# A change to a kernel

A Trainium2 kernel in raw Bass. Each change is traced through the code before it is run; then its result is given, and at the end why.

## The inputs

From the reference program:

~~~python
kernel_name = 'mk_vit_tower_d4_tok_img1024_r4_58a3f1'
~~~

The reference program's inputs, by name, type and shape:

~~~text
x: float32 [16, 3, 96, 96]
L0_tok_W: float32 [256, 768]
L0_tok_b: float32 [256]
L0_attn_A: float32 [256, 256]
L0_attn_B: float32 [256, 256]
L0_attn_C: float32 [256, 256]
L0_attn_gamma: float32 [256]
L0_attn_beta: float32 [256]
L0_ffn_rms_w: float32 [256]
L0_ffn_gate_w: float32 [8, 256]
L0_ffn_W1: float32 [8, 256, 1024]
L0_ffn_b1: float32 [8, 1024]
L0_ffn_W2: float32 [8, 1024, 256]
L0_ffn_b2: float32 [8, 256]
L1_attn_W_in: float32 [256, 512]
L1_attn_W_x: float32 [256, 288]
L1_attn_W_dt: float32 [256, 256]
L1_attn_b_dt: float32 [256]
L1_attn_A_log: float32 [256, 16]
L1_attn_D_param: float32 [256]
L1_attn_W_out: float32 [256, 256]
L1_attn_ln_g: float32 [256]
L1_attn_ln_b: float32 [256]
L1_ffn_gate_W: float32 [256, 4]
L1_ffn_gate_b: float32 [4]
L1_ffn_W1: float32 [4, 256, 256]
L1_ffn_b1: float32 [4, 256]
L1_ffn_g1: float32 [4, 256]
L1_ffn_be1: float32 [4, 256]
L1_ffn_W2: float32 [4, 256, 256]
L1_ffn_b2: float32 [4, 256]
L1_ffn_g2: float32 [4, 256]
L1_ffn_be2: float32 [4, 256]
L2_attn_w_up: float32 [1024, 256]
L2_attn_b_up: float32 [1024]
L2_attn_conv_w: float32 [512, 1, 4]
L2_attn_conv_b: float32 [512]
L2_attn_skip: float32 [512]
L2_attn_w_f: float32 [128, 4, 4]
L2_attn_w_i: float32 [128, 4, 4]
L2_attn_w_h: float32 [128, 4, 4]
L2_attn_w_down: float32 [256, 512]
L2_attn_b_down: float32 [256]
L2_ffn_gate_w: float32 [8, 256]
L2_ffn_w1: float32 [8, 256, 704]
L2_ffn_w2: float32 [8, 704, 256]
L2_ffn_w3: float32 [8, 256, 704]
L2_ffn_sw1: float32 [256, 384]
L2_ffn_sw2: float32 [384, 256]
L2_ffn_sw3: float32 [256, 384]
L3_attn_nu_log: float32 [128]
L3_attn_theta_log: float32 [128]
L3_attn_gamma_log: float32 [128]
L3_attn_B_re: float32 [128, 256]
L3_attn_B_im: float32 [128, 256]
L3_attn_C_re: float32 [256, 128]
L3_attn_C_im: float32 [256, 128]
L3_attn_D: float32 [256, 256]
L3_ffn_sg: float32 [704, 256]
L3_ffn_su: float32 [704, 256]
L3_ffn_sd: float32 [256, 704]
L3_ffn_rg: float32 [7, 704, 256]
L3_ffn_ru: float32 [7, 704, 256]
L3_ffn_rd: float32 [7, 256, 704]
L3_ffn_wr: float32 [7, 256]
L3_ffn_rb: float32 [7]
~~~

## The kernel

This version passes the check below. Parts that the changes do not touch are left out, as marked.

~~~python
from contextlib import ExitStack
import numpy as np
import concourse.bass as bass
from concourse import mybir
F32 = mybir.dt.float32
BF16 = mybir.dt.bfloat16
I32 = mybir.dt.int32
U32 = mybir.dt.uint32
ALU = mybir.AluOpType
ACT = mybir.ActivationFunctionType
AX = mybir.AxisListType
NB, L = 16, 36
T = NB * L
D = 256
KD = D // 128
TT = 96
NT = T // TT
TH = T // 2
E = 8
# ... lines 20 to 23 left out
INNER = 512
KI = INNER // 128
# ... lines 26 to 29 left out
PATCH_K = 768 // 128
# ... lines 31 to 44 left out
LN_EPS, RMS_EPS = 1e-5, 1e-6
# ... lines 46 to 62 left out
GATES = {"ffn0": 0, "ffn1": 1, "ffn2": 2, "ffn3": 3}
def tower(nc, patches, w_tok, w_rnn, w_moe0, b2_moe0, w_in, w_x, w_dt, w_out, w_l1, be2_l1, w_up, w_gates, w_down,
# ... lines 65 to 67 left out
    with ctx:
# ... lines 69 to 71 left out
        def sem(name):
            if name not in sems:
                sems[name] = ctx.enter_context(nc.semaphore(name))
            return sems[name]
        PS = ctx.enter_context(nc.psum_tensor("PS", [128, 8, 512], F32))
        def CM(d, h):
            return PS[:, 2 * h + d, 0:TH]
        def TM(j, n=1):
            return PS[0:TT, 4 + j // 2, (j % 2) * D:(j % 2 + n) * D]
        H = sb("H", [TT, NT, D])
        XH = sb("XH", [TT, NT, D])
        XT = sb("XT", [128, KD, T])
        TMP = sb("TMP", [TT, NT, D])
# ... lines 85 to 88 left out
        rowv = sb("rowv", [TT, NROW_BC])
# ... lines 90 to 93 left out
        mv = sb("mv", [TT, NT, 2])
        rs = sb("rs", [TT, NT, 6])
        rs_i = sb("rs_i", [TT, NT], I32)
        wrnn_s = sb("wrnn_s", [128, 3, KD, D])
# ... lines 98 to 106 left out
        combT = sb("combT", [E, T])
# ... lines 108 to 158 left out
        patch_s = part(0, PATCH_K, T)
        wtok_s = part(PATCH_K * T, PATCH_K, D)
        HN = part(PATCH_K * (T + D), KD, T)
        o_ = PATCH_K * (T + D) + KD * T
        A_p = part(o_, 3 * KD * D // 2).bitcast(BF16).rearrange("p (i k d) -> p i k d", i=3, k=KD)
        A_rest = part(o_ + 3 * KD * D // 2, KD, D)
        h_p = part(o_ + 5 * KD * D // 2, 3 * KD * NB // 2).bitcast(BF16).rearrange("p (i k b l) -> p i k b l", i=3, k=KD, l=1)
        h_rest = part(o_ + 5 * KD * D // 2 + 3 * KD * NB // 2, KD, NB)
        bias_f = [part(PATCH_K * (T + D) + (KD + 4 + 4 * i) * T, NROW - NROW_BC)[0:3] for i in range(4)]
# ... lines 168 to 182 left out
        U2 = KI * T
        wup_s = part(0, KD, 2 * INNER)
        wg_s = part(2 * 2 * INNER, 3, KI, 128)
        wdn_s = part(2 * 2 * INNER + 3 * KI * 128, KI, D)
        o2 = 2 * 2 * INNER + 3 * KI * 128 + KI * D
        xm = part(o2, KI, T)
        zz = part(o2 + U2, KI, T)
        ac = part(o2 + 2 * U2, KI, T)
        df = part(o2 + 3 * U2, KI, T)
        hsig = part(o2 + 4 * U2, KI, T)
        fi = part(o2 + 5 * U2, KI, 2, T)
        cosT, sinT, ncosg, cosg, sing = (sb(n, [128, L]) for n in ("cosT", "sinT", "nsinT", "cosg", "sing"))
        nsinT = ncosg
        lam = sb("lam", [128, T])
        lru_c = sb("lru_c", [128, 12])
# ... lines 198 to 209 left out
        def over_blocks(eng, nb, emit):
            emit(0, 0, 0)
            with eng.Fori(0, (nb - 1) // 2) as i:
# ... lines 213 to 218 left out
        def inner(x):
            return x.rearrange("p (b l) -> p b l", l=L)[:, :, 1:L]
        def row(name, w=D, i=0):
            return rowv[:, ROW[name] + i * w:ROW[name] + (i + 1) * w]
        @block.sync
        def _(sp):
# ... lines 225 to 232 stand in the diff
            load(rowv[:, :], rows[:, 0:NROW_BC].to_broadcast([TT, NROW_BC]), "const")
            load(bias_f[0], rows[:, NROW_BC:NROW].to_broadcast([3, NROW - NROW_BC]), "const")
            load(gatew[:, :, :, :], gate_w, "const")
            load(wrnn_s[:, :, :, :], w_rnn, "rnn")
            load(b20_s[:, :], b2_moe0, "rnn")
            load(win_s[:, :, :], w_in, "l1a")
            load(wx_s[:, :, :], w_x, "l1a")
            load(wdt_s[:, :, :], w_dt, "l1a")
            load(wout_s[:, :, :], w_out, "l1a")
            load(wl1_s[:, :, :, :, :], w_l1, "l1f")
            load(be2_s[:, :], be2_l1, "l1f")
            load(wsh[:, 0:SH2], w_sh2, "sh2")
            load(wlru_s[:, :, :], w_lru[:, 0:4], "lru")
            load(wlruD_s[:, :, :], w_lru[:, 4:6], "lru")
# ... lines 247 to 249 left out
            def expert_blocks(name, w):
                s = STAGE[name]
                nb, at = NBLK[name], BLK0[name]
                def expert_of(b):
                    return sp.value_load(eid[0:1, bass.ds(b, 1)], min_val=0, max_val=NEXP[name] - 1)
                def half(e, p, x):
                    o_ = sum(HLEN[name][:x])
                    n_ = HLEN[name][x]
                    src = w[bass.ds(e, 1), :, o_:o_ + n_].rearrange("e p n -> (e p) n")
                    sp.dma_start(wbuf[p][:, o_:o_ + n_], src).then_inc(sem(f"w{p}{x}"), 16)
                def rows_in(b, p):
                    sp.dma_start(xslot[p], x_slots[bass.ds(SB * b, SB), :]).then_inc(sem(f"x{p}"), 16)
                def rows_out(b, p):
                    sp.wait_ge(sem("y_sb"), b + (at + 1 + 2))
                    sp.dma_start(y_slots[bass.ds(SB * b, SB), :], y_s[p]).then_inc(sem(f"y{p}"), 16)
# ... lines 265 to 293 left out
            with sp.Fori(1, NS // 4) as i:
                for n in range(4):
                    sp.wait_ge(sem("dbx_done"), 4 * i + (n - 3))
                    sp.dma_start(bcB[:, n], bc_scratch[bass.ds(4 * i + n, 1), :].to_broadcast([128, T]))\
                        .then_inc(sem(f"B{n}"), 16)
                    sp.wait_ge(sem("hc_done"), 4 * i + (n - 1))
                    sp.dma_start(bcC[:, n], bc_scratch[bass.ds(4 * i + (NS + n), 1), :].to_broadcast([128, T]))\
# ... lines 301 to 309 left out
            for j in range(NT):
                sp.wait_ge(sem("out_tile"), j + 1)
                sp.dma_start(out_v[:, j], H[:, j]).then_inc(sem("stored"), 16)
            sp.wait_ge(sem("stored"), 16 * NT)
        @block.tensor
        def _(pe):
            def mm(out_, l, r, start=True, stop=True):
                return nc.tensor.matmul(out_, l, r, start=start, stop=stop, skip_group_check=True)
# ... lines 318 to 334 left out
            def ranks(name):
# ... lines 336 to 338 left out
                mm(PS[0:TT, 3, 128:128 + E * NT], tri[:, 1, :], mv_).then_inc(sem("ranks"), 1)
            def routed(name):
# ... lines 341 to 366 left out
                def down(b, p, x):
# ... lines 368 to 372 left out
                    for c in range(n_c):
                        rows_ = min(128, HU[name][x] - 128 * c)
                        last = mm(PS[:, 4 + p, 0:D], hid_b[x][0:rows_, SB * c:SB * (c + 1)],
# ... lines 376 to 387 left out
                with pe.Fori(0, (nb - 2) // 2) as i:
# ... lines 389 to 394 left out
            def residual_tiles(n_acc, halves):
                for j in range(3 * halves[0], 3 * halves[-1] + 3):
                    if j % 3 == 0:
                        pe.wait_ge(sem("yt_ready"), 2 * (n_acc - 1) + 1 + j // 3)
                    for d in range(KD):
                        last = nc.tensor.transpose(PS[0:TT, 4 + j // 2, (j % 2) * D + 128 * d:(j % 2) * D + 128 * (d + 1)],
                                                   YT[:, d, tsl(j)], ident[:, :])
                    last.then_inc(sem("tm_ready"), 1)
            def shared(name, widths, halves=(0, 1)):
# ... lines 404 to 406 left out
                def up(h, c):
# ... lines 408 to 410 left out
                    for v_ in range(2):
                        for k in range(KD):
                            o_ = (v_ * KD + k) * f + 128 * c
                            last = mm(PS[:, 4 + 2 * (i % 2) + v_, 0:TH], wsh[:, o_:o_ + 128], XT[:, k, hsl(h)],
                                      k == 0, k == KD - 1)
                    last.then_inc(sem("sup"), 1)
                def down(h, c):
# ... lines 418 to 421 left out
                    for d in range(KD):
                        o_ = 2 * KD * f + D * c + 128 * d
                        last = mm(PS[:, d, 0:TH], wsh[0:widths[c], o_:o_ + 128], shid[0:widths[c], i % 2, :],
# ... lines 425 to 430 left out
                        up(*b_)
                    down(*a_)
                residual_tiles(STAGE[name], halves)
            def token_products(name, tiles_of, n_k, rhs, pre=None):
                s = SUB[name]
                for j in range(NT):
# ... lines 437 to 448 stand in the diff
            pe.wait_ge(sem("xt_ready"), 2)
            for m in range(KD):
                for lh in range(2):
                    for k in range(KD):
                        xv = XT[:, k, :].rearrange("p (b l) -> p l b", l=L)[:, 18 * lh:18 * (lh + 1), :]
                        last = mm(PS[:, 4 + 2 * lh + m, 0:TH], wrnn_s[:, 1, k, 128 * m:128 * (m + 1)], xv, k == 0, False)
            last.then_inc(sem("rnn_x"), 1)
            HNv = HN[:, :, :].rearrange("p k (b l) -> p k b l", l=L)
            def rnn_step(lh, at, t):
                for i, (what, parts_of_a) in enumerate((("rnn_h", 3), ("rnn_h2", 2), ("rnn_h3", 1))):
                    pe.wait_ge(sem(what), t)
                    for a_ in range(parts_of_a):
                        for m in range(KD):
                            for k in range(KD):
                                last = mm(PS[:, 4 + 2 * lh + m, bass.ds(at, NB)], A_p[:, a_, k, 128 * m:128 * (m + 1)],
                                          h_p[:, i, k, :, 0], False, False)
                return last
            pe.wait_ge(sem("A_split"), 1)
            with pe.Fori(1, 18) as t:
                rnn_step(0, t * NB, t).then_inc(sem("rnn_z"), 1)
            with pe.Fori(18, 36) as t:
                rnn_step(1, t * NB - 18 * NB, t).then_inc(sem("rnn_z"), 1)
            pe.wait_ge(sem("rnn_h"), L)
            token_products("attn0", lambda k, j: HN[:, k, tsl(j)], KD, lambda k: wrnn_s[:, 2, k, :])
# ... lines 473 to 479 left out
            last.then_inc(sem("combT_psum"), 1)
            pe.wait_ge(sem("combT_ready"), 1)
            for j in range(NT):
                mm(TM(j), combT[:, tsl(j)], b20_s[:, :]).then_inc(sem("tm_ready"), 1)
# ... lines 484 to 488 left out
            for m in range(2 * KD):
                for h in range(2):
                    for k in range(KD):
                        last = mm(PS[:, 4 + 2 * (m % 2) + h, 0:TH], win_s[:, k, 128 * m:128 * (m + 1)], XT[:, k, hsl(h)],
# ... lines 493 to 496 left out
            for h in range(2):
                for k in range(KD):
                    last = mm(PS[0:2 * NS, h, 0:TH], wx_s[:, k, D:D + 2 * NS], xs[:, k, hsl(h)], k == 0, k == KD - 1)
            last.then_inc(sem("bc_psum"), 1)
            pe.wait_ge(sem("xz_read"), 4)
            for m in range(KD):
                for h in range(2):
                    for k in range(KD):
                        last = mm(PS[:, 4 + 2 * h + m, 0:TH], wx_s[:, k, 128 * m:128 * (m + 1)], xs[:, k, hsl(h)],
# ... lines 506 to 508 left out
            for m in range(KD):
                for h in range(2):
                    for k in range(KD):
                        last = mm(PS[:, 4 + 2 * h + m, 0:TH], wdt_s[:, k, 128 * m:128 * (m + 1)], dr[:, k, hsl(h)],
# ... lines 513 to 516 left out
            for h in range(2):
                for d in range(KD):
                    mm(CM(d, h), diagD[:, d, :], xs[:, d, hsl(h)], True, False)
            pe.sem_inc(sem("hc_read"), 2)
            with pe.Fori(0, NS // 2) as i:
                for n in range(2):
                    pe.wait_ge(sem("hc_done"), 2 * i + (n + 3))
                    for h in range(2):
                        for d in range(KD):
                            last = mm(CM(d, h), ident[:, :], hC[:, n, d, hsl(h)], False, False)
                    last.then_inc(sem("hc_read"), 1)
            pe.wait_ge(sem("ys_ready"), 1)
            token_products("attn1", lambda k, j: ys[:, k, tsl(j)], KD, lambda k: wout_s[:, k, :])
            transpose_x("ffn1")
            gate_logits("ffn1")
            def first_products(e):
                for q in range(NT // 2):
                    if e:
                        pe.wait_ge(sem("e1_n1"), 3 * (e - 1) + q + 1)
                    for j in (2 * q, 2 * q + 1):
                        z = PS[0:TT, q, (j % 2) * D:(j % 2 + 1) * D]
                        mm(z, ones3[:, :], bias_p[:, e * D:(e + 1) * D], True, False)
                        for k in range(KD):
                            last = mm(z, XT[:, k, tsl(j)], wl1_s[:, 0, e, k, :], False, k == KD - 1)
                    last.then_inc(sem("e1_z1"), 1)
            def n1_transposes(e):
                for q in range(NT // 2):
                    i = 3 * e + q
                    pe.wait_ge(sem("e1_n1"), i + 1)
                    if i >= 2:
                        pe.wait_ge(sem("e1_h"), i - 1)
# ... lines 548 to 552 left out
            def second_products(e):
                for q in range(NT // 2):
                    pe.wait_ge(sem("e1_h"), 3 * e + q + 1)
                    if e:
                        pe.wait_ge(sem("e1_u"), 3 * (e - 1) + q + 1)
                    for j in (2 * q, 2 * q + 1):
                        z = PS[0:TT, 4 + q, (j % 2) * D:(j % 2 + 1) * D]
                        mm(z, ones3[:, :], bias_p[:, (E1 + e) * D:(E1 + e + 1) * D], True, False)
                        for k in range(KD):
                            last = mm(z, n1T[:, k, tsl(j)], wl1_s[:, 1, e, k, :], False, k == KD - 1)
# ... lines 563 to 569 stand in the diff
                last.then_inc(sem("combT_psum"), 1)
# ... lines 571 to 584 stand in the diff
                    n1_transposes(e)
            transpose_x("attn2")
            pe.wait_ge(sem("ld_l2a"), 48)
            pe.wait_ge(sem("xt_ready"), 2 * SUB["attn2"] + 2)
            for m in range(2 * KI):
                if m >= 4:
                    pe.wait_ge(sem("up_read"), m - 3)
                for h in range(2):
                    for k in range(KD):
                        last = mm(PS[:, 2 * (m % 4) + h, 0:TH], wup_s[:, k, 128 * m:128 * (m + 1)], XT[:, k, hsl(h)],
                                  k == 0, k == KD - 1)
                last.then_inc(sem("up_psum"), 1)
            pe.wait_ge(sem("up_read"), 2 * KI)
            for m in range(KI):
                pe.wait_ge(sem("ac_ready"), m + 1)
                for g in (2, 0, 1):
                    if m >= 1:
                        pe.wait_ge(sem("hidden_read" if g == 2 else "gates_read"), m)
# ... lines 603 to 614 stand in the diff
            pe.wait_ge(sem("ld_sh2"), 16)
            shared("ffn2", [128] * CS)
            pe.wait_ge(sem("side_added"), 2)
            routed("ffn2")
            transpose_x("attn3")
            pe.wait_ge(sem("ld_lru"), 32)
            pe.wait_ge(sem("xt_ready"), 2 * SUB["attn3"] + 2)
            for v in range(2):
                for h in range(2):
                    for k in range(KD):
                        last = mm(PS[:, 4 + 2 * v + h, 0:TH], wlru_s[:, v, 128 * k:128 * (k + 1)], XT[:, k, hsl(h)],
# ... lines 626 to 628 left out
            for j in range(NT):
                mm(TM(j), lt[8][:, tsl(j)], wlru_s[:, 2, :], True, False)
                mm(TM(j), lt[9][:, tsl(j)], wlru_s[:, 3, :], False, False)
                for k in range(KD):
                    last = mm(TM(j), XT[:, k, tsl(j)], wlruD_s[:, k, :], False, k == KD - 1)
                last.then_inc(sem("tm_ready"), 1)
# ... lines 635 to 644 left out
        def _(act):
            def xt_copy(name, scale=None):
                s = SUB[name]
                for h in range(2):
                    act.wait_ge(sem("xt_psum"), 2 * s + h + 1)
                    if scale is None:
                        nc.scalar.activation(XT[:, :, TH * h:TH * (h + 1)], PS[:, 2 * h:2 * h + 2, 0:TH], ACT.Copy)\
                            .then_inc(sem("xt_ready"), 1)
                    else:
                        for d in range(KD):
                            last = nc.scalar.activation(XT[:, d, TH * h:TH * (h + 1)], CM(d, h), ACT.Copy,
                                                        scale=col(scale, d))
                        last.then_inc(sem("xt_ready"), 1)
            def gate_exp(name, with_comb):
                g = GATES[name]
                act.wait_ge(sem("gate_shifted"), g + 1)
                nc.scalar.activation(ge[:, :, :], gl[:, :, :], ACT.Exp).then_inc(sem("gate_exp"), 1)
                if with_comb:
                    act.wait_ge(sem("combT_psum"), g + 1)
                    nc.scalar.activation(combT[:, :].rearrange("p (h t) -> p h t", h=2), PS[0:E, 0:2, 0:TH], ACT.Copy)\
                        .then_inc(sem("combT_ready"), 1)
            def routed(name):
                at, nb = BLK0[name], NBLK[name]
                two_in = name != "ffn0"
                def x_copy(b, p):
                    act.wait_ge(sem("xt_t"), b + (at + 1))
                    if two_in:
                        nc.scalar.activation(xbT[p], PS[:, 6 + p, 0:KD * SB].rearrange("p (k s) -> p k s", k=KD), ACT.Copy)\
                            .then_inc(sem("xbT"), 1)
                    else:
                        for d in range(KD):
                            last = nc.scalar.activation(xbT[p][:, d, :], PS[:, 6 + p, SB * d:SB * (d + 1)], ACT.Copy,
# ... lines 677 to 689 left out
                def y_copy(b, hb, p):
                    act.wait_ge(sem("downd"), 2 * b + (2 * at + 2))
                    act.wait_ge(sem(f"y{p}"), 16 * hb + 16 * (USE0[name][p] + 1))
                    nc.scalar.activation(y_s[p], PS[:, 4 + p, 0:D], ACT.Copy).then_inc(sem("y_sb"), 1)
# ... lines 694 to 702 left out
                with act.Fori(0, (nb - 2) // 2) as i:
# ... lines 704 to 709 left out
            def shared(name, steps, halves=(0, 1)):
                for i in range(SHN[name] + steps * halves[0], SHN[name] + steps * (halves[-1] + 1)):
# ... lines 712 to 714 left out
                    nc.scalar.activation(sact[:, i % 2, :], PS[:, 4 + 2 * (i % 2), 0:TH], ACT.Silu).then_inc(sem("ssilu"), 1)
                    if (i - SHN[name]) % steps == steps - 1:
                        h = (i - SHN[name]) // steps
                        act.wait_ge(sem("sdown"), i + 1)
                        nc.scalar.activation(YT[:, :, TH * h:TH * (h + 1)], PS[:, 0:2, 0:TH], ACT.Copy)\
                            .then_inc(sem("yt_ready"), 1)
            act.wait_ge(sem("ld_const"), 16 * 6)
            nc.scalar.activation(lru_c[:, 0:1], col("nu"), ACT.Exp).then_inc(sem("lru_a"), 1)
            nc.scalar.activation(lru_c[:, 2:3], col("theta"), ACT.Exp).then_inc(sem("lru_a"), 1)
# ... lines 724 to 732 stand in the diff
            nc.scalar.activation(h_p[:, 0], PS[:, 4:6, 0:NB], ACT.Tanh).then_inc(sem("rnn_h1"), 1)
            nc.scalar.activation(HNv[:, :, :, 0:1], PS[:, 4:6, 0:NB], ACT.Tanh).then_inc(sem("rnn_h"), 1)
            with act.Fori(1, 18) as t:
                act.wait_ge(sem("rnn_z"), t)
                act.wait_ge(sem("rnn_x"), 1)
                nc.scalar.activation(h_p[:, 0], PS[:, 4:6, bass.ds(t * NB, NB)], ACT.Tanh).then_inc(sem("rnn_h1"), 1)
                nc.scalar.activation(HNv[:, :, :, bass.ds(t, 1)], PS[:, 4:6, bass.ds(t * NB, NB)], ACT.Tanh)\
                    .then_inc(sem("rnn_h"), 1)
            with act.Fori(18, 36) as t:
                act.wait_ge(sem("rnn_z"), t)
                act.wait_ge(sem("rnn_x"), 1)
# ... lines 744 to 749 stand in the diff
            act.sem_inc(sem("y0"), 16)
            act.sem_inc(sem("y1"), 16)
            routed("ffn0")
            xt_copy("attn1")
            for m in range(4):
                act.wait_ge(sem("xz_psum"), m + 1)
                b = 4 + 2 * (m % 2)
                dst = xs[:, m, :] if m < 2 else zs[:, m - 2, :]
                nc.scalar.activation(dst.rearrange("p (h t) -> p h t", h=2), PS[:, b:b + 2, 0:TH],
                                     ACT.Copy if m < 2 else ACT.Silu).then_inc(sem("xz_read"), 1)
            act.wait_ge(sem("bc_psum"), 1)
            for h in range(2):
                nc.scalar.activation(bc_s[0:2 * NS, TH * h:TH * (h + 1)], PS[0:2 * NS, h, 0:TH], ACT.Copy)\
                    .then_inc(sem("bc_rows"), 1)
            act.wait_ge(sem("dr_psum"), 1)
            for h in range(2):
                nc.scalar.activation(dr[:, :, TH * h:TH * (h + 1)], PS[:, 4 + 2 * h:6 + 2 * h, 0:TH], ACT.Copy)\
                    .then_inc(sem("dr_ready"), 1)
            act.wait_ge(sem("dt_psum"), 1)
            for m in range(KD):
                nc.scalar.activation(hs_[:, 1, m].rearrange("p (h t) -> p h t", h=2), PS[:, 4 + m:8:2, 0:TH], ACT.Abs,
# ... lines 771 to 779 left out
            with act.Fori(0, NS // 2) as i:
                for n in range(2):
                    act.wait_ge(sem("scan_done"), 2 * i + (n + 1))
                    for d in range(KD):
                        act.wait_ge(sem("delta_ready"), 1)
                        last = nc.scalar.activation(inner(dA[:, n, d, :]), inner(dl[:, d, :]), ACT.Exp,
                                                    scale=A_s[:, d, bass.ds(2 * i + n, 1)])
# ... lines 787 to 792 stand in the diff
                    for j in range(NT):
                        if e:
                            act.wait_ge(sem("e1_t"), 3 * e)
                        ins = nc.scalar.activation(n1[0:TT, j, :], PS[0:TT, j // 2, (j % 2) * D:(j % 2 + 1) * D],
                                                   ACT.Identity, bias=nmr1[:, j:j + 1], scale=r1[:, j:j + 1])
                        if j % 2:
                            ins.then_inc(sem("e1_n1"), 1)
                    for q in range(NT // 2):
                        i = 3 * e + q
                        act.wait_ge(sem("e1_t"), i + 1)
                        if e:
                            act.wait_ge(sem("e1_z2"), 3 * e)
                        for d in range(KD):
                            last = nc.scalar.activation(n1T[:, d, 2 * TT * q:2 * TT * (q + 1)],
# ... lines 807 to 816 stand in the diff
                    for j in range(NT):
                        if f >= 2:
                            act.wait_ge(sem("e1_add"), 3 * (f - 2) + j // 2 + 1)
                        ins = nc.scalar.activation(eu[0:TT, f % 2, j, :], PS[0:TT, 4 + j // 2, (j % 2) * D:(j % 2 + 1) * D],
                                                   ACT.Identity, bias=nmr2[:, j:j + 1], scale=r2[:, j:j + 1])
                        if j % 2:
                            ins.then_inc(sem("e1_u"), 1)
            xt_copy("attn2")
            for m in range(2 * KI):
                act.wait_ge(sem("up_psum"), m + 1)
                b = 2 * (m % 4)
                dst = xm[:, m, :] if m < KI else zz[:, m - KI, :]
                nc.scalar.activation(dst.rearrange("p (h t) -> p h t", h=2), PS[:, b:b + 2, 0:TH],
                                     ACT.Identity if m < KI else ACT.Silu, bias=col("b_up", m)).then_inc(sem("up_read"), 1)
            for m in range(KI):
# ... lines 832 to 835 left out
            for m in range(KI):
                act.wait_ge(sem("gates_psum"), m + 1)
                nc.scalar.activation(two(df[:, m, :]), PS[:, 4:6, 0:TH], ACT.Copy).then_inc(sem("hidden_read"), 1)
                for g in range(2):
                    nc.scalar.activation(two(fi[:, m, g]), PS[:, 2 * g:2 * g + 2, 0:TH], ACT.Abs)\
# ... lines 841 to 843 left out
            for m in range(KI):
                act.wait_ge(sem("g_exp"), m + 1)
                nc.scalar.activation(fi[:, m], fi[:, m], ACT.Ln, bias=1.0).then_inc(sem("g_ln"), 1)
            for m in range(KI):
# ... lines 848 to 850 left out
                for g, sign in ((0, 1.0), (1, -1.0)):
                    nc.scalar.activation(fi[:, m, g], xm[:, m, :], ACT.Sigmoid, scale=sign).then_inc(sem("sig"), 1)
# ... lines 853 to 863 left out
        def _(pool):
# ... lines 865 to 868 left out
            pool.wait_ge(sem("ld_const"), 16 * 6)
# ... lines 870 to 875 left out
            step(g.tensor_tensor(rest, bf, hi, ALU.subtract), 2)
            step(g.tensor_copy(mid, rest), 3)
            step(g.tensor_tensor(rest, rest, mid, ALU.subtract), 4)
# ... lines 879 to 883 left out
            def dispatch(name, choices):
# ... lines 885 to 888 left out
                for k in range(choices):
                    for j in range(NT):
                        pool.indirect_dma_start(x_slots, bass.IndirectOffsetOnAxis(ap=posu[:, k, j:j + 1], axis=0),
                                                XH[:, j, :], None).then_inc(sem("scattered"), 16)
            def collect(name, choices):
# ... lines 894 to 897 left out
                for j in range(NT):
                    for k in range(choices):
                        pool.indirect_dma_start(Yg[0:TT, k, j * D:(j + 1) * D], None, y_slots[0:SB * NBLK[name], :],
                                                bass.IndirectOffsetOnAxis(ap=posu[:, k, j:j + 1], axis=0))\
                            .then_inc(sem(f"row{k}{j}"), 16)
# ... lines 903 to 919 left out
            for m in range(KI):
                pool.wait_ge(sem("g_ln"), m + 1)
                nc.gpsimd.tensor_tensor(fi[:, m, 0], fi[:, m, 0], fi[:, m, 1], ALU.subtract).then_inc(sem("ln_diff"), 1)
            for m in range(KI):
                pool.wait_ge(sem("h2_gate"), m + 1)
                nc.gpsimd.tensor_tensor(xm[:, m, :], df[:, m, :], zz[:, m, :], ALU.mult).then_inc(sem("h2_ready"), 1)
# ... lines 926 to 930 left out
        def _(dve):
            v = nc.vector
            chain = [0]
            def link(ins):
                chain[0] += 1
                ins.then_inc(sem("dve_step"), 1)
                dve.wait_ge(sem("dve_step"), chain[0])
            def mark(ins):
                chain[0] += 1
                ins.then_inc(sem("dve_step"), 1)
            def join():
                dve.wait_ge(sem("dve_step"), chain[0])
            def tile_in(before, j):
                dve.wait_ge(sem("tm_ready"), before + 2 * (j // 2) + 2)
            def rsqrt(dst, var, eps):
                x, y, a = rs[:, :, 0], rs[:, :, 1], rs[:, :, 2]
                link(v.tensor_scalar(x, var, eps, None, ALU.add))
                link(v.tensor_scalar(rs_i[:, :], rs[:, :, 0].bitcast(I32), 1, None, ALU.logical_shift_right))
                link(v.tensor_scalar(y.bitcast(I32), rs_i[:, :], -1.0, 1597463007.0, ALU.mult, ALU.add))
                for n in range(3):
                    link(v.tensor_tensor(a, y, y, ALU.mult))
                    link(v.scalar_tensor_tensor(a, a, -0.5, x, ALU.mult, ALU.mult))
                    link(v.scalar_tensor_tensor(dst if n == 2 else y, a, 1.5, y, ALU.add, ALU.mult))
# ... lines 954 to 957 left out
            def all_stats(x):
                join()
                for j in range(NT):
                    mark(v.bn_stats(stats[:, j, :], x[:, j, :]))
                join()
                for j in range(NT):
                    mark(v.bn_aggr(mv[:, j, :], stats[:, j, :]))
            RSTD = rs[:, :, 3]
# ... lines 966 to 969 left out
            def layer_norm_h():
                join()
                rsqrt(RSTD, mv[:, :, 1], LN_EPS)
                norm_to_xh()
# ... lines 974 to 1007 left out
            def weights(name, second, over_chosen, with_comb):
                g = GATES[name]
                dve.wait_ge(sem("gate_exp"), g + 1)
                dve.wait_ge(sem("masks"), STAGE[name] + 1) if name in STAGE else None
                mkt = mks[:, :, :].rearrange("p e j -> p j e")
                link(v.tensor_tensor(gk[:, :, :], mkt, ge[:, :, :], ALU.mult))
                link(v.tensor_reduce(gs[:, :], (gk if over_chosen else ge)[:, :, :], AX.X, ALU.add))
                link(v.reciprocal(gs[:, :], gs[:, :]))
                if with_comb:
                    v.tensor_tensor(comb[:, :, :], gk[:, :, :], gs[:, :, None].to_broadcast([TT, NT, E]), ALU.mult)\
                        .then_inc(sem("comb_ready"), 1)
                if name in STAGE:
                    if with_comb:
                        dve.wait_ge(sem("comb_ready"), g + 1)
                    for k in range(2 if second else 1):
                        link(v.tensor_tensor(gk[:, :, :], msk[:, k].rearrange("p e j -> p j e"), ge[:, :, :], ALU.mult))
                        link(v.tensor_reduce(wgt[:, k, :], gk[:, :, :], AX.X, ALU.add))
                        link(v.tensor_tensor(wgt[:, k, :], wgt[:, k, :], gs[:, :], ALU.mult))
            def places(name, second):
# ... lines 1027 to 1041 left out
                mark(v.tensor_tensor(excl, incl, n_, ALU.subtract))
                mark(v.tensor_tensor(pre[:, :, :], pre[:, :, :], cnt[:, :, :], ALU.subtract))
                join()
                mark(v.tensor_reduce(eid_s[:, :], eid_f[:, :, :], AX.X, ALU.add))
                mark(v.tensor_tensor(pre[:, :, :], pre[:, :, :], ej(PS[0:TT, 3, 64:64 + E * NT]), ALU.add))
                join()
# ... lines 1048 to 1052 left out
                join()
                for k in range(nk):
                    mark(v.tensor_reduce(pos[:, k, :], posf[:, k].rearrange("p e j -> p j e"), AX.X, ALU.add))
                join()
                v.tensor_copy(posu[:, 0:nk, :], pos[:, 0:nk, :]).then_inc(sem("pos_ready"), 1)
            def side_tiles(tm0, n, tiles=range(NT)):
                for j in tiles:
                    if len(tiles) == NT:
                        tile_in(tm0, j)
                    else:
                        dve.wait_ge(sem("tm_ready"), tm0 + tiles[-1] + 1)
                    ins = v.tensor_tensor(H[:, j, :], H[:, j, :], TM(j), ALU.add)
# ... lines 1065 to 1068 left out
                join()
                dve.wait_ge(sem("side_added"), n)
            def shared(name, steps, halves=(0, 1)):
                for i in range(SHN[name] + steps * halves[0], SHN[name] + steps * (halves[-1] + 1)):
# ... lines 1073 to 1078 left out
                    v.tensor_tensor(shid[:, i % 2, :], sact[:, i % 2, :], PS[:, 5 + 2 * (i % 2), 0:TH], ALU.mult)\
# ... lines 1080 to 1091 left out
                over_blocks(dve, nb, emit)
            def collect_tile(name, j, choices, uses):
                for k in range(choices):
                    dve.wait_ge(sem(f"row{k}{j}"), 16 * uses[k])
                    link(v.scalar_tensor_tensor(H[:, j, :], Yg[0:TT, k, j * D:(j + 1) * D], wgt[:, k, j:j + 1],
                                                H[:, j, :], ALU.mult, ALU.add))
            def collect(name, choices, uses):
# ... lines 1099 to 1104 stand in the diff
            link(v.tensor_copy(c_(4), c_(2)))
            link(v.tensor_scalar(lru_c[:, 8:10], lru_c[:, 4:6], float(1 / (2 * np.pi)), ROUND_MAGIC, ALU.mult, ALU.add))
            link(v.tensor_scalar(lru_c[:, 8:10], lru_c[:, 8:10], -ROUND_MAGIC, None, ALU.add))
            link(v.scalar_tensor_tensor(lru_c[:, 4:6], lru_c[:, 8:10], -TWO_PI_HI, lru_c[:, 4:6], ALU.mult, ALU.add))
            link(v.scalar_tensor_tensor(lru_c[:, 4:6], lru_c[:, 8:10], -TWO_PI_LO, lru_c[:, 4:6], ALU.mult, ALU.add))
            v.tensor_scalar(lru_c[:, 6:8], lru_c[:, 4:6], -3.1415925, 3.1415925, ALU.max, ALU.min)\
                .then_inc(sem("lru_reduced"), 1)
            mark(v.memset(cosT[:, 0:1], 1.0))
            mark(v.memset(sinT[:, 0:1], 0.0))
            join()
            dve.wait_ge(sem("lru_sc"), 2)
            n = 1
            while n < L - 1:
                w = min(n, L - 1 - n)
                cr, si = cosT[:, n:n + 1], sinT[:, n:n + 1]
                C1, S1 = cosT[:, 1:1 + w], sinT[:, 1:1 + w]
                C2, S2 = cosT[:, n + 1:n + 1 + w], sinT[:, n + 1:n + 1 + w]
                mark(v.tensor_scalar(cosg[:, 0:w], S1, si, None, ALU.mult))
                mark(v.tensor_scalar(sing[:, 0:w], S1, cr, None, ALU.mult))
                join()
                mark(v.scalar_tensor_tensor(C2, C1, cr, cosg[:, 0:w], ALU.mult, ALU.subtract))
                mark(v.scalar_tensor_tensor(S2, C1, si, sing[:, 0:w], ALU.mult, ALU.add))
                join()
                n += w
            mark(v.tensor_scalar(cosg[:, :], cosT[:, :], c_(3), None, ALU.mult))
            mark(v.tensor_scalar(sing[:, :], sinT[:, :], c_(3), None, ALU.mult))
            mark(v.tensor_scalar(nsinT[:, :], sinT[:, :], -1.0, None, ALU.mult))
# ... lines 1132 to 1173 stand in the diff
            link(v.tensor_tensor(rs[:, :, 4], RSTD, RSTD, ALU.mult))
            link(v.tensor_tensor(rs[:, :, 4], rs[:, :, 4], mv[:, :, 1], ALU.mult))
            rsqrt(rs[:, :, 5], rs[:, :, 4], RMS_EPS)
            link(v.tensor_tensor(RSTD, RSTD, rs[:, :, 5], ALU.mult))
            norm_to_xh()
            gates("ffn0", False, False)
            places("ffn0", False)
            weights("ffn0", False, False, True)
            side_tiles(2 * NT, 1)
            collect("ffn0", 1, (1, 0))
            def residual(tm0):
                for q in range(NT // 2):
                    dve.wait_ge(sem("tm_ready"), tm0 + 2 * q + 2)
                    hp = H[:, 2 * q:2 * q + 2, :]
                    mark(v.tensor_tensor(hp, hp, TM(2 * q, 2).rearrange("p (j d) -> p j d", d=D), ALU.add))
                all_stats(H)
            layer_norm_h()
# ... lines 1191 to 1193 left out
            join()
            dve.sem_inc(sem("diag_ready"), 1)
            mark(v.memset(dA[:, :, :, :].rearrange("p n k (b l) -> p (n k b) l", l=L)[:, :, 0:1], 0.0))
            dve.wait_ge(sem("dt_abs"), KD)
            for m in range(KD):
                mark(v.tensor_scalar(dr[:, m, :].rearrange("p (h t) -> p h t", h=2), PS[:, 4 + m:8:2, 0:TH],
# ... lines 1200 to 1204 left out
            link(v.scalar_tensor_tensor(ee, u, 1.0, ee, ALU.subtract, ALU.subtract))
            link(v.scalar_tensor_tensor(dl[:, :, :], dr[:, :, :], 0.0, ee, ALU.max, ALU.subtract))
# ... lines 1207 to 1228 left out
            with dve.Fori(0, NS // 4 - 1) as i:
# ... lines 1230 to 1237 left out
            link(v.tensor_tensor(ys[:, :, 0:TH], PS[:, 0:2, 0:TH], zs[:, :, 0:TH], ALU.mult))
            v.tensor_tensor(ys[:, :, TH:T], PS[:, 2:4, 0:TH], zs[:, :, TH:T], ALU.mult).then_inc(sem("ys_ready"), 1)
            normed_residual(3 * NT, "ln_g", "ln_b")
            layer_norm_h()
            gates("ffn1", True, True, "gate_b1")
            def add_pairs(e, stats_too=False):
                for q in range(NT // 2):
                    dve.wait_ge(sem("e1_ug"), 3 * e + q + 1)
                    dve.wait_ge(sem("e1_add"), 3 * (e - 1) + q + 1) if e else None
                    hp = H[:, 2 * q:2 * q + 2, :]
                    v.tensor_tensor(hp, hp, eu[0:TT, e % 2, 2 * q:2 * q + 2, :], ALU.add).then_inc(sem("e1_add"), 1)
                    if stats_too:
                        dve.wait_ge(sem("e1_add"), 3 * e + q + 1)
                        for j in (2 * q, 2 * q + 1):
                            tile_stats(H[:, j, :], j)
            def product_norm(ready, e, bank, scale, shift, done, weight=None):
# ... lines 1254 to 1256 left out
                join()
                for j in range(NT):
                    mark(v.bn_aggr(mv[:, j, :], stats[:, j, :]))
                join()
                rsqrt(scale[:, :], mv[:, :, 1], LN_EPS)
                if weight is not None:
                    link(v.tensor_tensor(scale[:, :], scale[:, :], weight, ALU.mult))
# ... lines 1264 to 1274 stand in the diff
                    join()
                    for q in range(NT // 2):
                        dve.wait_ge(sem("tm_ready"), 4 * NT + 2 * q + 2)
                        hp = H[:, 2 * q:2 * q + 2, :]
                        v.tensor_tensor(hp, hp, TM(2 * q, 2).rearrange("p (j d) -> p j d", d=D), ALU.add)\
                            .then_inc(sem("be2_added"), 1)
                    dve.wait_ge(sem("be2_added"), 3)
# ... lines 1282 to 1287 left out
            layer_norm_h()
            for j in range(NT):
                mark(v.tensor_tensor(H[:, j, :], H[:, j, :], row("b_down"), ALU.add))
            for m in range(KI):
                dve.wait_ge(sem("up_read"), m + 1)
                link(v.tensor_scalar(df[:, m, :], xm[:, m, :], col("conv_w", 4 * m + 3), col("conv_b", m), ALU.mult, ALU.add))
                for back in range(1, 4):
                    xv = xm[:, m, :].rearrange("p (b l) -> p b l", l=L)[:, :, 0:L - back]
                    dv = df[:, m, :].rearrange("p (b l) -> p b l", l=L)[:, :, back:L]
# ... lines 1297 to 1303 left out
            for m in range(KI):
                dve.wait_ge(sem("g_abs"), 2 * m + 2)
                link(v.tensor_scalar(two(xm[:, m, :]), PS[:, 2:4, 0:TH], 0.0, None, ALU.min))
                v.scalar_tensor_tensor(two(xm[:, m, :]), PS[:, 0:2, 0:TH], 0.0, two(xm[:, m, :]), ALU.min,
                                       ALU.subtract).then_inc(sem("gates_read"), 1)
            for m in range(KI):
                dve.wait_ge(sem("ln_diff"), m + 1)
                dve.wait_ge(sem("gates_read"), m + 1)
                v.tensor_tensor(xm[:, m, :], xm[:, m, :], fi[:, m, 0], ALU.subtract).then_inc(sem("diff_ready"), 1)
            for m in range(KI):
# ... lines 1314 to 1317 left out
                mark(v.memset(fi[:, m, 0].rearrange("p (b l) -> p b l", l=L)[:, :, 0:1], 0.0))
                join()
                link(v.tensor_tensor_scan(xm[:, m, :], fi[:, m, 0], df[:, m, :], 0.0, ALU.mult, ALU.add))
                xv = xm[:, m, :].rearrange("p (b l) -> p b l", l=L)
                v.scalar_tensor_tensor(df[:, m, :].rearrange("p (b l) -> p b l", l=L),
                                            ac[:, m, :].rearrange("p (b l) -> p b l", l=L), col("skip", m),
                                            xv[:, :, L - 1:L].to_broadcast([128, NB, L]), ALU.mult, ALU.add)\
                    .then_inc(sem("h2_gate"), 1)
            residual(5 * NT)
            join()
            layer_norm_h()
            gates("ffn2", True, False)
            places("ffn2", True)
            weights("ffn2", True, False, False)
# ... lines 1332 to 1335 left out
            layer_norm_h()
            dve.wait_ge(sem("u_psum"), 1)
            ur = PS[:, 4:6, 0:TH].rearrange("p h (b l) -> p h b l", l=L)
            ui = PS[:, 6:8, 0:TH].rearrange("p h (b l) -> p h b l", l=L)
            def tab(t):
                return t[:, None, None, :].to_broadcast([128, 2, NB // 2, L])
# ... lines 1342 to 1363 left out
            v.tensor_tensor(lt[8], lt[0], lt[1], ALU.subtract).then_inc(sem("s_ready"), 1)
            v.tensor_tensor(lt[9], lt[2], lt[3], ALU.subtract).then_inc(sem("s_ready"), 1)
# ... lines 1366 to 1377 left out
            for j in range(3, NT):
                dve.wait_ge(sem("tm_ready"), 9 * NT)
                v.tensor_tensor(H[:, j, :], H[:, j, :], TM(j), ALU.add).then_inc(sem("out_tile"), 1)
# ... lines 1381 to 1466 left out
~~~

## The check

Each version is built for the chip and then run in the instruction-level simulator with its race detector on. The run must end, and the outputs must be finite and agree with the reference within bounds. A version can fail by a data race, a semaphore race, a deadlock, NaN or inf, wrong values, a read of memory that it has not written, or a refusal by the build. The simulator fills memory that was never written with NaN and refuses most reads of bytes that still belong to an earlier tile.

## Change 1, to the kernel above

~~~diff
--- before.py
+++ after.py
@@ -225,8 +225,8 @@
             def load(dst, src, name):
                 sp.dma_start(dst, src).then_inc(sem("ld_" + name), 16)
             for k in range(PATCH_K):
-                load(patch_s[:, k], patches[:, k], "patch")
-                load(wtok_s[:, k], w_tok[:, k], "patch")
+                load(patch_s[:, k], patches[:, k], f"patch{k}")
+                load(wtok_s[:, k], w_tok[:, k], f"patch{k}")
             load(ident[:, :], ident_in, "const")
             load(tri[:, :, :], tri_in, "const")
             load(colv[:, :], cols, "const")
@@ -437,12 +437,19 @@
                     for k in range(n_k):
                         last = mm(TM(j), tiles_of(k, j), rhs(k), k == 0, k == n_k - 1)
                     last.then_inc(sem("tm_ready"), 1)
+            def products_by_block(n_k, wait_for, tiles_of, rhs):
+                for k in range(n_k):
+                    wait_for(k)
+                    for j in range(NT):
+                        last = mm(TM(j), tiles_of(k, j), rhs(k), k == 0 and j % 2 == 0, k == n_k - 1)
+                        if k == n_k - 1:
+                            last.then_inc(sem("tm_ready"), 1)
             def tsl(j):
                 return slice(TT * j, TT * (j + 1))
             def hsl(h):
                 return slice(TH * h, TH * (h + 1))
-            pe.wait_ge(sem("ld_patch"), 16 * 2 * PATCH_K)
-            token_products("attn0", lambda k, j: patch_s[:, k, tsl(j)], PATCH_K, lambda k: wtok_s[:, k, :])
+            products_by_block(PATCH_K, lambda k: pe.wait_ge(sem(f"ld_patch{k}"), 32),
+                              lambda k, j: patch_s[:, k, tsl(j)], lambda k: wtok_s[:, k, :])
             pe.wait_ge(sem("ld_const"), 16 * 6)
             transpose_x("attn0")
             pe.wait_ge(sem("ld_rnn"), 32)
@@ -563,7 +570,6 @@
                     last.then_inc(sem("e1_z2"), 1)
             def second_shifts():
                 pe.wait_ge(sem("comb_ready"), GATES["ffn1"] + 1)
-                pe.wait_ge(sem("e1_h"), 3)
                 for j in range(NT):
                     last = nc.tensor.transpose(PS[0:E, 3 + 4 * (j // 3), TT * (j % 3):TT * (j % 3 + 1)], comb[:, j, :],
                                                ident[0:TT, 0:TT])
@@ -571,14 +577,15 @@
                 pe.wait_ge(sem("combT_ready"), GATES["ffn1"] + 1)
                 for j in range(NT):
                     mm(TM(j), combT[:, tsl(j)], be2_s[:, :]).then_inc(sem("tm_ready"), 1)
-                pe.wait_ge(sem("be2_added"), 3)
             pe.wait_ge(sem("ld_l1f"), 32)
             pe.wait_ge(sem("bias_ready"), 1)
             for e in range(E1 + 1):
                 if e < E1:
                     first_products(e)
+                if e == 0:
+                    second_shifts()
                 if e == 1:
-                    second_shifts()
+                    pe.wait_ge(sem("be2_added"), 3)
                 if e:
                     second_products(e - 1)
                 if e < E1:
@@ -603,12 +610,8 @@
                     for h in range(2):
                         last = mm(PS[:, 2 * g + h, 0:TH], wg_s[:, g, m, :], ac[:, m, hsl(h)])
                 last.then_inc(sem("gates_psum"), 1)
-            for k in range(KI):
-                pe.wait_ge(sem("h2_ready"), k + 1)
-                for j in range(NT):
-                    last = mm(TM(j), xm[:, k, tsl(j)], wdn_s[:, k, :], k == 0 and j % 2 == 0, k == KI - 1)
-                    if k == KI - 1:
-                        last.then_inc(sem("tm_ready"), 1)
+            products_by_block(KI, lambda k: pe.wait_ge(sem("h2_ready"), k + 1),
+                              lambda k, j: xm[:, k, tsl(j)], lambda k: wdn_s[:, k, :])
             transpose_x("ffn2")
             gate_logits("ffn2")
             ranks("ffn2")
@@ -724,9 +727,6 @@
             nc.scalar.activation(lru_c[:, 3:4], col("gamma"), ACT.Exp).then_inc(sem("lru_a"), 1)
             act.wait_ge(sem("lru_a"), 3)
             nc.scalar.activation(lru_c[:, 1:2], lru_c[:, 0:1], ACT.Exp, scale=-1.0).then_inc(sem("lru_b"), 1)
-            act.wait_ge(sem("lru_reduced"), 1)
-            nc.scalar.activation(sinT[:, 1:2], lru_c[:, 6:7], ACT.Sin).then_inc(sem("lru_sc"), 1)
-            nc.scalar.activation(cosT[:, 1:2], lru_c[:, 7:8], ACT.Sin).then_inc(sem("lru_sc"), 1)
             xt_copy("attn0")
             HNv = HN[:, :, :].rearrange("p k (b l) -> p k b l", l=L)
             act.wait_ge(sem("rnn_x"), 1)
@@ -744,6 +744,9 @@
                 nc.scalar.activation(h_p[:, 0], PS[:, 6:8, bass.ds(t * NB - 18 * NB, NB)], ACT.Tanh).then_inc(sem("rnn_h1"), 1)
                 nc.scalar.activation(HNv[:, :, :, bass.ds(t, 1)], PS[:, 6:8, bass.ds(t * NB - 18 * NB, NB)], ACT.Tanh)\
                     .then_inc(sem("rnn_h"), 1)
+            act.wait_ge(sem("lru_reduced"), 1)
+            nc.scalar.activation(sinT[:, 1:2], lru_c[:, 6:7], ACT.Sin).then_inc(sem("lru_sc"), 1)
+            nc.scalar.activation(cosT[:, 1:2], lru_c[:, 7:8], ACT.Sin).then_inc(sem("lru_sc"), 1)
             xt_copy("ffn0", "rms_w")
             gate_exp("ffn0", True)
             act.sem_inc(sem("y_sb"), 2)
@@ -787,6 +790,9 @@
                     last.then_inc(sem("dA_ready"), 1)
             xt_copy("ffn1")
             gate_exp("ffn1", False)
+            act.wait_ge(sem("combT_psum"), GATES["ffn1"] + 1)
+            nc.scalar.activation(combT[:, :].rearrange("p (h t) -> p h t", h=2), PS[0:E, 3:8:4, 0:TH], ACT.Copy)\
+                .then_inc(sem("combT_ready"), 1)
             for e in range(E1 + 1):
                 if e < E1:
                     act.wait_ge(sem("e1_r1"), e + 1)
@@ -807,10 +813,6 @@
                                                         PS[:, 3 + 4 * (i % 2), 2 * TT * d:2 * TT * (d + 1)], ACT.Relu,
                                                         bias=col("be1", e * KD + d), scale=col("g1", e * KD + d))
                         last.then_inc(sem("e1_h"), 1)
-                if e == 0:
-                    act.wait_ge(sem("combT_psum"), GATES["ffn1"] + 1)
-                    nc.scalar.activation(combT[:, :].rearrange("p (h t) -> p h t", h=2), PS[0:E, 3:8:4, 0:TH], ACT.Copy)\
-                        .then_inc(sem("combT_ready"), 1)
                 if e:
                     f = e - 1
                     act.wait_ge(sem("e1_r2"), f + 1)
@@ -1099,6 +1101,42 @@
                 for j in range(NT):
                     collect_tile(name, j, choices, uses)
                     tile_stats(H[:, j, :], j)
+            for j in range(NT):
+                tile_in(0, j)
+                mark(v.tensor_tensor(H[:, j, :], TM(j), row("tok_b"), ALU.add))
+            all_stats(H)
+            layer_norm_h()
+            def normed_residual(tm0, scale_row, shift_row):
+                for j in range(NT):
+                    mark(v.tensor_tensor(H[:, j, :], H[:, j, :], row(shift_row), ALU.add))
+                for q in range(NT // 2):
+                    dve.wait_ge(sem("tm_ready"), tm0 + 2 * q + 2)
+                    mark(v.tensor_tensor(TMP[:, 2 * q:2 * q + 2, :], TM(2 * q, 2).rearrange("p (j d) -> p j d", d=D),
+                                         XH[:, 2 * q:2 * q + 2, :], ALU.add))
+                all_stats(TMP)
+                join()
+                rsqrt(RSTD, mv[:, :, 1], LN_EPS)
+                for j in range(NT):
+                    mark(v.scalar_tensor_tensor(TMP[:, j, :], TMP[:, j, :], mv[:, j, 0:1], row(scale_row), ALU.subtract,
+                                                ALU.mult))
+                join()
+                for j in range(NT):
+                    mark(v.scalar_tensor_tensor(H[:, j, :], TMP[:, j, :], rs[:, j, 3:4], H[:, j, :], ALU.mult, ALU.add))
+                all_stats(H)
+            dve.wait_ge(sem("ld_rnn"), 32)
+            link(v.tensor_copy(A_p[:, 0], wrnn_s[:, 0]))
+            link(v.tensor_tensor(A_rest[:, :, :], wrnn_s[:, 0], A_p[:, 0], ALU.subtract))
+            link(v.tensor_copy(A_p[:, 1], A_rest[:, :, :]))
+            v.tensor_tensor(A_p[:, 2], A_rest[:, :, :], A_p[:, 1], ALU.subtract).then_inc(sem("A_split"), 1)
+            HNv = HN[:, :, :].rearrange("p k (b l) -> p k b l", l=L)
+            with dve.Fori(0, L - 1) as t:
+                dve.wait_ge(sem("rnn_h"), t + 1)
+                v.tensor_tensor(h_p[:, 1], HNv[:, :, :, bass.ds(t, 1)], h_p[:, 0], ALU.subtract).then_inc(sem("rnn_h2"), 1)
+                v.tensor_tensor(h_rest[:, :, :, None], HNv[:, :, :, bass.ds(t, 1)], h_p[:, 0], ALU.subtract)\
+                    .then_inc(sem("rnn_rest"), 1)
+                dve.wait_ge(sem("rnn_h2"), t + 1)
+                dve.wait_ge(sem("rnn_rest"), t + 1)
+                v.tensor_tensor(h_p[:, 2], h_rest[:, :, :, None], h_p[:, 1], ALU.subtract).then_inc(sem("rnn_h3"), 1)
             dve.wait_ge(sem("lru_b"), 1)
             c_ = lambda i: lru_c[:, i:i + 1]
             link(v.tensor_scalar(c_(5), c_(2), float(np.pi / 2), None, ALU.add))
@@ -1132,42 +1170,6 @@
             link(v.memset(lam[:, :], 1.0))
             link(v.memset(lam[:, :].rearrange("p (b l) -> p b l", l=L)[:, :, 0:1], 0.0))
             link(v.tensor_scalar(lam[:, :], lam[:, :], c_(1), None, ALU.mult))
-            for j in range(NT):
-                tile_in(0, j)
-                mark(v.tensor_tensor(H[:, j, :], TM(j), row("tok_b"), ALU.add))
-            all_stats(H)
-            layer_norm_h()
-            def normed_residual(tm0, scale_row, shift_row):
-                for j in range(NT):
-                    mark(v.tensor_tensor(H[:, j, :], H[:, j, :], row(shift_row), ALU.add))
-                for q in range(NT // 2):
-                    dve.wait_ge(sem("tm_ready"), tm0 + 2 * q + 2)
-                    mark(v.tensor_tensor(TMP[:, 2 * q:2 * q + 2, :], TM(2 * q, 2).rearrange("p (j d) -> p j d", d=D),
-                                         XH[:, 2 * q:2 * q + 2, :], ALU.add))
-                all_stats(TMP)
-                join()
-                rsqrt(RSTD, mv[:, :, 1], LN_EPS)
-                for j in range(NT):
-                    mark(v.scalar_tensor_tensor(TMP[:, j, :], TMP[:, j, :], mv[:, j, 0:1], row(scale_row), ALU.subtract,
-                                                ALU.mult))
-                join()
-                for j in range(NT):
-                    mark(v.scalar_tensor_tensor(H[:, j, :], TMP[:, j, :], rs[:, j, 3:4], H[:, j, :], ALU.mult, ALU.add))
-                all_stats(H)
-            dve.wait_ge(sem("ld_rnn"), 32)
-            link(v.tensor_copy(A_p[:, 0], wrnn_s[:, 0]))
-            link(v.tensor_tensor(A_rest[:, :, :], wrnn_s[:, 0], A_p[:, 0], ALU.subtract))
-            link(v.tensor_copy(A_p[:, 1], A_rest[:, :, :]))
-            v.tensor_tensor(A_p[:, 2], A_rest[:, :, :], A_p[:, 1], ALU.subtract).then_inc(sem("A_split"), 1)
-            HNv = HN[:, :, :].rearrange("p k (b l) -> p k b l", l=L)
-            with dve.Fori(0, L - 1) as t:
-                dve.wait_ge(sem("rnn_h"), t + 1)
-                v.tensor_tensor(h_p[:, 1], HNv[:, :, :, bass.ds(t, 1)], h_p[:, 0], ALU.subtract).then_inc(sem("rnn_h2"), 1)
-                v.tensor_tensor(h_rest[:, :, :, None], HNv[:, :, :, bass.ds(t, 1)], h_p[:, 0], ALU.subtract)\
-                    .then_inc(sem("rnn_rest"), 1)
-                dve.wait_ge(sem("rnn_h2"), t + 1)
-                dve.wait_ge(sem("rnn_rest"), t + 1)
-                v.tensor_tensor(h_p[:, 2], h_rest[:, :, :, None], h_p[:, 1], ALU.subtract).then_inc(sem("rnn_h3"), 1)
             normed_residual(NT, "gamma", "beta")
             join()
             rsqrt(RSTD, mv[:, :, 1], LN_EPS)
@@ -1264,11 +1266,11 @@
                 v.scalar_tensor_tensor(shift[:, :], mv[:, :, 0], -1.0, scale[:, :], ALU.mult, ALU.mult)\
                     .then_inc(sem(done), 1)
                 dve.wait_ge(sem(done), e + 1)
+            weights("ffn1", True, True, True)
             for e in range(E1 + 1):
                 if e < E1:
                     product_norm("e1_z1", e, 0, r1, nmr1, "e1_r1")
                 if e == 0:
-                    weights("ffn1", True, True, True)
                     for q in range(NT // 2):
                         hp = H[:, 2 * q:2 * q + 2, :]
                         mark(v.tensor_tensor(hp, hp, XH[:, 2 * q:2 * q + 2, :], ALU.add))
~~~

### Trace

1. The hunks, in order.
   - SP: the patch and token weight loads move from `ld_patch` to six semaphores `ld_patch0..5`, two DMAs each.
   - PE: a new helper `products_by_block` issues the embedding products k-outer into `TM(0..5)` (banks 4, 5, 6), with a wait per k.
   - PE: `second_shifts` loses its waits on `e1_h` and `be2_added`.
   - PE: `second_shifts` runs at e == 0 after `first_products(0)`, and the `be2_added` wait goes to e == 1.
   - PE: the down product uses the new helper.
   - ACT: the two `Sin` activations (`lru_reduced`, `lru_sc`) move after the recurrence loops.
   - ACT: the `combT` copy of banks 3 and 7 moves ahead of the expert loop.
   - DVE: the token embedding, first norm, `normed_residual` definition, `A_p` split and recurrence loop move ahead of the LRU table work, so ahead of `dve.wait_ge(sem("lru_b"), 1)`.
   - DVE: `weights("ffn1", ...)` moves ahead of `product_norm(0)`.

2. Patch semaphores. Can a wait for 32 be met early? Each `ld_patch{k}` gets 16 from `patch_s[:, k]` and 16 from `wtok_s[:, k]`, and the only printed wait is for 32, the sum. The Trainium skill states that a partial count says nothing about which bytes landed, but the full count does; 32 is the full count of both DMAs. Five more semaphores net; the total cannot be formed from the printed lines.

3. `products_by_block`, accumulation flags. For k = 0, j = 0 has start True: it clears bank 4's bits and overwrites columns 0..255. j = 1 has start False on columns 256..511 of bank 4, whose bits were just cleared, so it overwrites. j = 2, 4 do the same for banks 5 and 6. For k = 1..4 nothing starts and all add; at k = 5 each j increments `tm_ready`, giving 1..6. The skill's PSUM page gives exactly this idiom: one start per bank, disjoint columns. `tile_in(0, j)` waits for 2, 2, 4, 4, 6, 6, so both tiles of a bank are done before DVE reads it. The down product has the same flags as its removed loop, with the `h2_ready` wait of k + 1 kept inside the lambda.

4. `second_shifts` at e == 0, banks 3 and 7. Who touched them last? The previous order had `n1_transposes(0)` write them first, which is why `e1_h` >= 3 was needed. Now the transposes of `comb` come before `n1_transposes(0)`. The ACT copy waits `combT_psum` >= 2, and PE waits `combT_ready` >= 2 inside `second_shifts` before `n1_transposes(0)` overwrites those banks. Bank 3 was an XT transpose target, read by `xt_copy("ffn1")`, and the gate path ends in `gate_exp`, which precedes `comb_ready` through DVE's wait on `gate_exp`. The body of `gates` is left out. The printed chain orders it.

5. Banks 4 to 6 in `second_shifts`. Their last reader is `normed_residual(3 * NT, ...)` on DVE, earlier than `comb_ready` = 2. After the products, DVE waits `tm_ready` 4*NT + 2, 4, 6 and raises `be2_added` to 3. At e == 1, PE does `first_products(1)` (banks 0..2), then `pe.wait_ge(sem("be2_added"), 3)`, then `second_products(0)` into banks 4..6. The write cannot overtake the reads.

6. Is there a cycle among the three engines there? DVE `weights` needs `gate_exp`, which ACT gives before it waits on `combT_psum`. PE `first_products(0)` needs no ACT result from the loop, then `comb_ready` comes from DVE. ACT copies, and PE goes on to `n1_transposes(0)`, waiting for `e1_n1`, from ACT after `e1_r1`, from DVE's `product_norm`. DVE's be2 adds wait for `tm_ready`, which PE has already been freed to give. It runs through.

7. The Sin move. ACT finishes both recurrence loops, then waits `lru_reduced`. DVE's loop has t = 0..34 and waits `rnn_h` 1..35; ACT supplies 36. At t = 0, 17 and 34, DVE gives `rnn_h3` = 1, 18, 35, which PE needs for steps 1, 18, 35. After the loop DVE reaches `lru_b` (already given), raises `lru_reduced`, and waits `lru_sc` >= 2; ACT then supplies it. No cycle. `sinT` and `cosT` column 1 are still written by ACT before DVE reads them.

8. The moved DVE block: which waits went with its old place? Before, DVE's first waits were `lru_b`, raised by ACT after `act.wait_ge(sem("ld_const"), 16 * 6)`. Everything after inherited the arrival of the six `const` loads. Now the first DVE data instructions are `tile_in(0, j)` and `v.tensor_tensor(H[:, j, :], TM(j), row("tok_b"), ALU.add)`.

9. `row("tok_b")` is a slice of `rowv`, and `rowv` is written by `load(rowv[:, :], ..., "const")`. Does `tm_ready` >= 2 carry `ld_const`? PE's increments come from `products_by_block`, which waits only on `ld_patch0..5`; `pe.wait_ge(sem("ld_const"), 16 * 6)` comes after those products. So `tm_ready` reaches 2, 4, 6 with no dependence on the const loads.

10. Does the order of DMA issue close it? `rowv` is loaded after the twelve patch loads on SP, so the patch semaphores filling does not show that `rowv` landed. The DMA page of the Trainium skill also says that completion is not FIFO per issuing engine. Does another DVE wait come earlier? The printed DVE prologue is `v = nc.vector`, `chain`, helper definitions; `tile_in` waits only on `tm_ready`, and `join` waits on DVE's own `dve_step`. The left-out stretches sit among helper definitions, and the old top-level code begins right at `lru_b`. No printed line waits on `ld_const` or on anything derived from it.

11. So the DMA write of `rowv` and DVE's read of it are unordered for j = 0, and for j = 1..5 likewise. If the DMA happens to land first the numbers are right, but the accesses are still a race; if it lands late, unwritten memory is read.

12. The rest of the moved block. `A_p` and `A_rest` wait on `ld_rnn` >= 32. The `h_p` and `HN` accesses wait on `rnn_h`, and `h_p[:, 2]` waits on `rnn_h2` and `rnn_rest`. The norm and `XH` work uses DVE's own steps. XT for attn0 follows PE's later `ld_const` wait. Nothing else was lost.

13. Weighing: the expert reorder, the products by block and the Sin move hold. The first DVE adds read `rowv` with the `ld_const` ordering removed, at the start of the kernel and on every schedule. A race detector is expected to report that write and read pair first; a read of unwritten memory is a schedule-dependent second. The remaining doubt is a left-out wait among the helpers.

Verdict before the run: it fails with a data race (chance of passing: 14 in 100).

### Result

The version failed with a data race.

~~~text
RaceCondition: Single-core race (core 0)
READ(rowv) without proper synchronization with prior op WRITE(rowv) that updates ld_const to 64, but this READ only waited on ld_const >= 0. The prior op is SDMA packets on HWDGE queue of SP (qSPDynamicHW) engines 0,1,2,3,4,5,6,7,8,9,10,11,12,13,14,15 (#15 on engine 0).
Prior Instruction I-67 :  SP DMACopy out=[dt.float32@rowv_set:[[2576, 96], [1, 2576]]] in=[dt.float32@rows_set:[[0, 96], [1, 2576]]] queue=qSPDynamicHW mode=Copy oob_is_err=True cce_op=AluOpType.bypass single_packet=False ant_dge_precooked=True  update:S[ld_const]+=16
Current Instruction I-3437 : DVE TensorTensor wait:S[tm_ready]>=2 out=[dt.float32@H_set:[[1536, 96], [1, 256]]] in=[dt.float32@PS_set+2048:[[4096, 96], [1, 256]], dt.float32@rowv_set:[[2576, 96], [1, 256]]] op=AluOpType.add  update:S[dve_step]++1
~~~

## Trying a fix

Steps 8 to 11 found this fault. The reader I-3437 waits on `tm_ready` >= 2 and on `ld_const` >= 0. The writer I-67 is the fourth of six const loads, hence 64. DVE needs its own wait for the full 96 before the moved block's first add.

~~~diff
--- before.py
+++ after.py
@@ -1102,4 +1102,5 @@
                     collect_tile(name, j, choices, uses)
                     tile_stats(H[:, j, :], j)
+            dve.wait_ge(sem("ld_const"), 16 * 6)
             for j in range(NT):
                 tile_in(0, j)
~~~

The wait for 96 covers all six const loads, so every later DVE read of `rowv` follows its write. SP issues those loads without waiting on DVE in the printed lines, so no cycle appears. The count is the same one that PE, ACT and Pool use. The remaining risk is a second fault in the expert reorder or the moved `Sin` lines, where steps 4 to 7 hold but some bodies are left out. Chance of passing: 87 in 100.

The patched version passed the check.

The run confirms that the one wait closes the race and that no second fault shows in the simulator; the patched version was not run on a chip. It cures the fault and keeps every hunk. The adds give up a start before all six `const` loads land, which one shared semaphore cannot narrow safely. Other mends were possible and were not run: a semaphore of its own for the `rowv` load, with a DVE wait for 16, or PE's `ld_const` wait placed ahead of the embedding products, so that `tm_ready` carries it. The expert reorder and the `Sin` move passed only together with the rest.

## Why change 1 failed

The deciding rule comes from the message and the Trainium skill's DMA page: a read of what a DMA writes must be ordered after that DMA, for instance by the reader's own wait for its full increment or through a semaphore that another engine raises after such a wait, and DMAs need not complete in issue order even on one queue. Before the change, `dve.wait_ge(sem("lru_b"), 1)` stood ahead of these adds, and ACT raises `lru_b` after its own `ld_const` wait. A chip can be harmed as well: engines run unsynchronised, and an add before the row lands uses stale bytes. How often it would is not run.

The trace in hindsight. The forecast of a data race was right. Steps 8 to 10 decided it, and they hold. The recounts hold too: `tile_in` waits 2, 2, 4, 4, 6, 6, and 36 increments of `rnn_h` against DVE waits up to 35 (PE's `pe.wait_ge(sem("rnn_h"), L)` needs all 36).

Step 10 partly rested on left-out DVE stretches, and step 4 on the unprinted body of `gates`. The result settles step 10: no hidden wait on `ld_const`. The patched version, which adds only the wait, passes, so the doubts of steps 4 to 7 on the expert reorder and the `Sin` move are settled in the simulator for the version as a whole. The possible read of unwritten memory in step 11 comes from the same missing wait, and no run showed it.

To carry over. When a block moves ahead of a wait on another engine's semaphore, list every DMA and every engine's work, the waiting engine's own included, that the wait carried, directly or indirectly. Then check that each access in the block that conflicts with one of them is still ordered after it, for instance by its own wait or through another engine's semaphore; for a DMA, such a wait must be for the full increment.
